# First full version of a two-layer CIN recommender tower: table gathers, three-way bf16 split, software-pipelined spread/multiply/contract over 16 chunks with register-driven loops, and MLP tail

A Trainium2 kernel in raw Bass, reviewed for correctness before it was run.

## The reference

~~~python
import numpy as np
import jax
import jax.numpy as jnp
def _softmax(x, axis=-1):
    return jax.nn.softmax(x, axis=axis)
def _gelu(x):
    return jax.nn.gelu(x, approximate=True)
def _silu(x):
    return jax.nn.silu(x)
def _sigmoid(x):
    return jax.nn.sigmoid(x)
def _layernorm(x, axis=-1, eps=1e-05):
    m = jnp.mean(x, axis=axis, keepdims=True)
    v = jnp.var(x, axis=axis, keepdims=True)
    return (x - m) / jnp.sqrt(v + eps)
def _scatter_add(tgt, idx, src, axis=0):
    return tgt.at[idx].add(src)
def _segment_sum(src, seg, n):
    return jax.ops.segment_sum(src, seg, n)
kernel_name = 'mk_dlrm_tower_d1_rec_r8_845043'
def setup_inputs(seed: int=0):
    np.random.seed(seed)
    _w = jnp.asarray
    def _rec_inputs():
        import jax
        import jax.numpy as jnp
        _tk = jax.random.key(seed)
        dense_ctx = jax.random.normal(jax.random.fold_in(_tk, 190), (512, 16), jnp.float32)
        ids = jnp.stack([jax.random.randint(jax.random.fold_in(_tk, 200 + f), (512,), 0, v, jnp.int32) for f, v in enumerate([1000, 1000, 1250, 1000, 1000, 125000, 125000, 1000, 1000, 125000, 12500, 125000, 1250, 1000, 12500, 1000, 1250, 125000, 12500, 125000, 1000, 1000, 1000, 1000, 1000, 1000, 1000, 125000, 1000, 12500, 1250, 1000, 125000, 1000, 1250, 125000, 12500, 1250, 1250])], axis=1)
        tbl_0 = 0.05 * jax.random.normal(jax.random.fold_in(_tk, 500 + 0), (1000, 16), jnp.float32)
        tbl_1 = 0.05 * jax.random.normal(jax.random.fold_in(_tk, 500 + 1), (1000, 16), jnp.float32)
        tbl_2 = 0.05 * jax.random.normal(jax.random.fold_in(_tk, 500 + 2), (1250, 16), jnp.float32)
        tbl_3 = 0.05 * jax.random.normal(jax.random.fold_in(_tk, 500 + 3), (1000, 16), jnp.float32)
        tbl_4 = 0.05 * jax.random.normal(jax.random.fold_in(_tk, 500 + 4), (1000, 16), jnp.float32)
        tbl_5 = 0.05 * jax.random.normal(jax.random.fold_in(_tk, 500 + 5), (125000, 16), jnp.float32)
        tbl_6 = 0.05 * jax.random.normal(jax.random.fold_in(_tk, 500 + 6), (125000, 16), jnp.float32)
        tbl_7 = 0.05 * jax.random.normal(jax.random.fold_in(_tk, 500 + 7), (1000, 16), jnp.float32)
        tbl_8 = 0.05 * jax.random.normal(jax.random.fold_in(_tk, 500 + 8), (1000, 16), jnp.float32)
        tbl_9 = 0.05 * jax.random.normal(jax.random.fold_in(_tk, 500 + 9), (125000, 16), jnp.float32)
        tbl_10 = 0.05 * jax.random.normal(jax.random.fold_in(_tk, 500 + 10), (12500, 16), jnp.float32)
        tbl_11 = 0.05 * jax.random.normal(jax.random.fold_in(_tk, 500 + 11), (125000, 16), jnp.float32)
        tbl_12 = 0.05 * jax.random.normal(jax.random.fold_in(_tk, 500 + 12), (1250, 16), jnp.float32)
        tbl_13 = 0.05 * jax.random.normal(jax.random.fold_in(_tk, 500 + 13), (1000, 16), jnp.float32)
        tbl_14 = 0.05 * jax.random.normal(jax.random.fold_in(_tk, 500 + 14), (12500, 16), jnp.float32)
        tbl_15 = 0.05 * jax.random.normal(jax.random.fold_in(_tk, 500 + 15), (1000, 16), jnp.float32)
        tbl_16 = 0.05 * jax.random.normal(jax.random.fold_in(_tk, 500 + 16), (1250, 16), jnp.float32)
        tbl_17 = 0.05 * jax.random.normal(jax.random.fold_in(_tk, 500 + 17), (125000, 16), jnp.float32)
        tbl_18 = 0.05 * jax.random.normal(jax.random.fold_in(_tk, 500 + 18), (12500, 16), jnp.float32)
        tbl_19 = 0.05 * jax.random.normal(jax.random.fold_in(_tk, 500 + 19), (125000, 16), jnp.float32)
        tbl_20 = 0.05 * jax.random.normal(jax.random.fold_in(_tk, 500 + 20), (1000, 16), jnp.float32)
        tbl_21 = 0.05 * jax.random.normal(jax.random.fold_in(_tk, 500 + 21), (1000, 16), jnp.float32)
        tbl_22 = 0.05 * jax.random.normal(jax.random.fold_in(_tk, 500 + 22), (1000, 16), jnp.float32)
        tbl_23 = 0.05 * jax.random.normal(jax.random.fold_in(_tk, 500 + 23), (1000, 16), jnp.float32)
        tbl_24 = 0.05 * jax.random.normal(jax.random.fold_in(_tk, 500 + 24), (1000, 16), jnp.float32)
        tbl_25 = 0.05 * jax.random.normal(jax.random.fold_in(_tk, 500 + 25), (1000, 16), jnp.float32)
        tbl_26 = 0.05 * jax.random.normal(jax.random.fold_in(_tk, 500 + 26), (1000, 16), jnp.float32)
        tbl_27 = 0.05 * jax.random.normal(jax.random.fold_in(_tk, 500 + 27), (125000, 16), jnp.float32)
        tbl_28 = 0.05 * jax.random.normal(jax.random.fold_in(_tk, 500 + 28), (1000, 16), jnp.float32)
        tbl_29 = 0.05 * jax.random.normal(jax.random.fold_in(_tk, 500 + 29), (12500, 16), jnp.float32)
        tbl_30 = 0.05 * jax.random.normal(jax.random.fold_in(_tk, 500 + 30), (1250, 16), jnp.float32)
        tbl_31 = 0.05 * jax.random.normal(jax.random.fold_in(_tk, 500 + 31), (1000, 16), jnp.float32)
        tbl_32 = 0.05 * jax.random.normal(jax.random.fold_in(_tk, 500 + 32), (125000, 16), jnp.float32)
        tbl_33 = 0.05 * jax.random.normal(jax.random.fold_in(_tk, 500 + 33), (1000, 16), jnp.float32)
        tbl_34 = 0.05 * jax.random.normal(jax.random.fold_in(_tk, 500 + 34), (1250, 16), jnp.float32)
        tbl_35 = 0.05 * jax.random.normal(jax.random.fold_in(_tk, 500 + 35), (125000, 16), jnp.float32)
        tbl_36 = 0.05 * jax.random.normal(jax.random.fold_in(_tk, 500 + 36), (12500, 16), jnp.float32)
        tbl_37 = 0.05 * jax.random.normal(jax.random.fold_in(_tk, 500 + 37), (1250, 16), jnp.float32)
        tbl_38 = 0.05 * jax.random.normal(jax.random.fold_in(_tk, 500 + 38), (1250, 16), jnp.float32)
        _rk = jax.random.fold_in(_tk, 7)
        W_top1 = 0.0693375 * jax.random.normal(jax.random.fold_in(_tk, 801), (208, 512), jnp.float32)
        W_top2 = 0.0441942 * jax.random.normal(jax.random.fold_in(_tk, 802), (512, 256), jnp.float32)
        W_top3 = 0.0625 * jax.random.normal(jax.random.fold_in(_tk, 803), (256, 1), jnp.float32)
        b_top1 = jnp.zeros((512,), jnp.float32)
        b_top2 = jnp.zeros((256,), jnp.float32)
        return (dense_ctx, ids, tbl_0, tbl_1, tbl_2, tbl_3, tbl_4, tbl_5, tbl_6, tbl_7, tbl_8, tbl_9, tbl_10, tbl_11, tbl_12, tbl_13, tbl_14, tbl_15, tbl_16, tbl_17, tbl_18, tbl_19, tbl_20, tbl_21, tbl_22, tbl_23, tbl_24, tbl_25, tbl_26, tbl_27, tbl_28, tbl_29, tbl_30, tbl_31, tbl_32, tbl_33, tbl_34, tbl_35, tbl_36, tbl_37, tbl_38, W_top1, b_top1, W_top2, b_top2, W_top3)
    dense_ctx, ids, tbl_0, tbl_1, tbl_2, tbl_3, tbl_4, tbl_5, tbl_6, tbl_7, tbl_8, tbl_9, tbl_10, tbl_11, tbl_12, tbl_13, tbl_14, tbl_15, tbl_16, tbl_17, tbl_18, tbl_19, tbl_20, tbl_21, tbl_22, tbl_23, tbl_24, tbl_25, tbl_26, tbl_27, tbl_28, tbl_29, tbl_30, tbl_31, tbl_32, tbl_33, tbl_34, tbl_35, tbl_36, tbl_37, tbl_38, W_top1, b_top1, W_top2, b_top2, W_top3 = _rec_inputs()
    def _L0_rec_setup():
        import jax, jax.numpy as jnp
        import numpy as np
        key = jax.random.key(seed)
        k1, k2, k3 = jax.random.split(key, 3)
        B, F0, D = (1024, 39, 16)
        L = 128
        hash_x = jax.random.normal(k1, (B, F0, D), dtype=jnp.float32)
        W0 = jax.random.normal(k2, (F0 * F0, L), dtype=jnp.float32) * 0.05
        W1 = jax.random.normal(k3, (F0 * (L // 2), L), dtype=jnp.float32) * 0.05
        return {'hash_x': hash_x, 'W0': W0, 'W1': W1}
    _L0_rec_all = _L0_rec_setup()
    _L0_rec_in = {k: v for k, v in _L0_rec_all.items() if k in ('W0', 'W1')}
    del _L0_rec_all
    return {'dense_ctx': dense_ctx, 'ids': ids, 'tbl_0': tbl_0, 'tbl_1': tbl_1, 'tbl_2': tbl_2, 'tbl_3': tbl_3, 'tbl_4': tbl_4, 'tbl_5': tbl_5, 'tbl_6': tbl_6, 'tbl_7': tbl_7, 'tbl_8': tbl_8, 'tbl_9': tbl_9, 'tbl_10': tbl_10, 'tbl_11': tbl_11, 'tbl_12': tbl_12, 'tbl_13': tbl_13, 'tbl_14': tbl_14, 'tbl_15': tbl_15, 'tbl_16': tbl_16, 'tbl_17': tbl_17, 'tbl_18': tbl_18, 'tbl_19': tbl_19, 'tbl_20': tbl_20, 'tbl_21': tbl_21, 'tbl_22': tbl_22, 'tbl_23': tbl_23, 'tbl_24': tbl_24, 'tbl_25': tbl_25, 'tbl_26': tbl_26, 'tbl_27': tbl_27, 'tbl_28': tbl_28, 'tbl_29': tbl_29, 'tbl_30': tbl_30, 'tbl_31': tbl_31, 'tbl_32': tbl_32, 'tbl_33': tbl_33, 'tbl_34': tbl_34, 'tbl_35': tbl_35, 'tbl_36': tbl_36, 'tbl_37': tbl_37, 'tbl_38': tbl_38, 'W_top1': W_top1, 'b_top1': b_top1, 'W_top2': W_top2, 'b_top2': b_top2, 'W_top3': W_top3, 'L0_rec_W0': _L0_rec_in['W0'], 'L0_rec_W1': _L0_rec_in['W1']}
def reference(dense_ctx, ids, tbl_0, tbl_1, tbl_2, tbl_3, tbl_4, tbl_5, tbl_6, tbl_7, tbl_8, tbl_9, tbl_10, tbl_11, tbl_12, tbl_13, tbl_14, tbl_15, tbl_16, tbl_17, tbl_18, tbl_19, tbl_20, tbl_21, tbl_22, tbl_23, tbl_24, tbl_25, tbl_26, tbl_27, tbl_28, tbl_29, tbl_30, tbl_31, tbl_32, tbl_33, tbl_34, tbl_35, tbl_36, tbl_37, tbl_38, W_top1, b_top1, W_top2, b_top2, W_top3, L0_rec_W0, L0_rec_W1):
    import jax
    import jax.numpy as jnp
    def _L0_rec_ref(hash_x, W0, W1):
        import jax, jax.numpy as jnp
        import numpy as np
        x0 = hash_x
        B, F0, D = x0.shape
        L = W0.shape[1]
        z0 = jnp.einsum('bid,bjd->bdij', x0, x0).reshape(B, D, F0 * F0)
        cur0 = jax.nn.relu(jnp.einsum('bdk,kl->bld', z0, W0))
        next_h, direct0 = jnp.split(cur0, 2, axis=1)
        Fk = next_h.shape[1]
        z1 = jnp.einsum('bid,bjd->bdij', x0, next_h).reshape(B, D, F0 * Fk)
        cur1 = jax.nn.relu(jnp.einsum('bdk,kl->bld', z1, W1))
        result = jnp.concatenate([direct0, cur1], axis=1)
        return jnp.sum(result, axis=-1)
    e = jnp.stack([tbl_0[ids[:, 0]], tbl_1[ids[:, 1]], tbl_2[ids[:, 2]], tbl_3[ids[:, 3]], tbl_4[ids[:, 4]], tbl_5[ids[:, 5]], tbl_6[ids[:, 6]], tbl_7[ids[:, 7]], tbl_8[ids[:, 8]], tbl_9[ids[:, 9]], tbl_10[ids[:, 10]], tbl_11[ids[:, 11]], tbl_12[ids[:, 12]], tbl_13[ids[:, 13]], tbl_14[ids[:, 14]], tbl_15[ids[:, 15]], tbl_16[ids[:, 16]], tbl_17[ids[:, 17]], tbl_18[ids[:, 18]], tbl_19[ids[:, 19]], tbl_20[ids[:, 20]], tbl_21[ids[:, 21]], tbl_22[ids[:, 22]], tbl_23[ids[:, 23]], tbl_24[ids[:, 24]], tbl_25[ids[:, 25]], tbl_26[ids[:, 26]], tbl_27[ids[:, 27]], tbl_28[ids[:, 28]], tbl_29[ids[:, 29]], tbl_30[ids[:, 30]], tbl_31[ids[:, 31]], tbl_32[ids[:, 32]], tbl_33[ids[:, 33]], tbl_34[ids[:, 34]], tbl_35[ids[:, 35]], tbl_36[ids[:, 36]], tbl_37[ids[:, 37]], tbl_38[ids[:, 38]]], axis=1)
    z = _L0_rec_ref(e, L0_rec_W0, L0_rec_W1)
    z = z.reshape(z.shape[0], -1)
    h = jnp.concatenate([z, dense_ctx], axis=1)
    h = jnp.maximum(h @ W_top1 + b_top1, 0.0)
    h = jnp.maximum(h @ W_top2 + b_top2, 0.0)
    y = h @ W_top3
    return y
_drawn_inputs = setup_inputs
def setup_inputs(seed=0):
    import zlib
    import numpy as np
    out = dict(_drawn_inputs(seed))
    spreads = {'b_top1': (0.0, 0.8), 'b_top2': (0.0, 0.453)}
    factors = {'tbl_0': 8.0,
     'tbl_1': 8.0,
     'tbl_2': 8.0,
     'tbl_3': 8.0,
     'tbl_4': 8.0,
     'tbl_5': 8.0,
     'tbl_6': 8.0,
     'tbl_7': 8.0,
     'tbl_8': 8.0,
     'tbl_9': 8.0,
     'tbl_10': 8.0,
     'tbl_11': 8.0,
     'tbl_12': 8.0,
     'tbl_13': 8.0,
     'tbl_14': 8.0,
     'tbl_15': 8.0,
     'tbl_16': 8.0,
     'tbl_17': 8.0,
     'tbl_18': 8.0,
     'tbl_19': 8.0,
     'tbl_20': 8.0,
     'tbl_21': 8.0,
     'tbl_22': 8.0,
     'tbl_23': 8.0,
     'tbl_24': 8.0,
     'tbl_25': 8.0,
     'tbl_26': 8.0,
     'tbl_27': 8.0,
     'tbl_28': 8.0,
     'tbl_29': 8.0,
     'tbl_30': 8.0,
     'tbl_31': 8.0,
     'tbl_32': 8.0,
     'tbl_33': 8.0,
     'tbl_34': 8.0,
     'tbl_35': 8.0,
     'tbl_36': 8.0,
     'tbl_37': 8.0,
     'tbl_38': 8.0,
     'L0_rec_W1': 8.0}
    for name, (base, spread) in spreads.items():
        noise = np.random.default_rng([zlib.crc32(name.encode()), seed]).standard_normal(out[name].shape)
        drawn = base * np.exp(spread * noise) if base else spread * noise
        out[name] = jnp.asarray(drawn.astype(out[name].dtype))
    for name, factor in factors.items():
        out[name] = (out[name] * factor).astype(out[name].dtype)
    return out
~~~

## The kernel

A first version; none has passed the check yet.

The kernel gathers 39 embeddings per sample and splits each fp32 value into three bf16 parts. It transposes them on TensorE and uses 0/1 spread matmuls to lay out the factors of every pairwise product, which VectorE multiplies and TensorE contracts with the weights. Layer 0 uses symmetry, taking 20 cyclic shifts with W0[ij]+W0[ji] instead of all 39×39 pairs. Each step runs layer 0 of chunk c+1 beside layer 1 of chunk c, over a four-bank PSUM ring with hand-placed semaphores and a four-way unrolled hardware loop. The MLP tail then runs once over all 512 samples.

~~~python
from contextlib import ExitStack
import numpy as np
import concourse.bass as bass
from concourse import mybir
ALU = mybir.AluOpType
ACT = mybir.ActivationFunctionType
F32 = mybir.dt.float32
BF16 = mybir.dt.bfloat16
I32 = mybir.dt.int32
AX_X = mybir.AxisListType.X
P = 128
F = 39
D = 16
B = 512
NF1 = 64
L = 128
PARTS = 3
XR = PARTS * F
BT = B // P
DC = 4
NC = DC * P
Q = D // DC
CH = BT * Q
SHIFTS = F // 2 + 1
T0 = -(-SHIFTS // 3)
T1 = -(-F // 2)
K0 = [F * min(3, SHIFTS - 3 * g) for g in range(T0)]
K1 = [NF1 * min(2, F - 2 * t) for t in range(T1)]
RING = 4
AHEAD = RING - 1
PER = T0 + T1
ITEMS = 1 + PER
H1, H2 = 512, 256
M1, M2 = H1 // P, H2 // P
DENSE = 16
T_AT = 10
CUR1_SUM_AT, DIRECT_SUM_AT = 3, T0 + 3
UNROLL = Q
LOOPS = (CH - 2) // UNROLL
assert ITEMS % RING == 0 and (1 + T0) % RING == 0
def spread_matrix():
    cols = [[p % F for p in range(XR)]]
    cols += [[(p % F + 3 * g + p // F) % F for p in range(K0[g])] for g in range(T0)]
    cols += [[2 * t + p // NF1 for p in range(K1[t])] for t in range(T1)]
    m = np.zeros((XR, 1 + T0 + T1, P), np.float32)
    for c, picks in enumerate(cols):
        for p, i in enumerate(picks):
            m[i::F, c, p] = 1.0
    return m
def tower(nc, ids, dense_t, tables, spread_c, ident_c, w0a, w0b, w1, wt1, b1, wt2, b2, wt3, out):
    with ExitStack() as ctx:
        def sb(name, shape, dt=F32):
            return ctx.enter_context(nc.sbuf_tensor(name, shape, dt))
        def bank(name):
            return ctx.enter_context(nc.psum_tensor(name, [P, NC], F32))
        def sem(name):
            return ctx.enter_context(nc.semaphore(name))
        ids_sb = sb("ids_sb", [P, BT * F], I32)
        spread = sb("spread", [XR, 1 + T0 + T1, P], BF16)
        ident = sb("ident", [P, P], BF16)
        w0_ij = sb("w0_ij", [XR, T0, L])
        w0_ji = sb("w0_ji", [XR, T0, L])
        w0_sum = sb("w0_sum", [XR, T0, L])
        w1_sb = sb("w1_sb", [P, T1, L])
        wt1_a = sb("wt1_a", [P, H1])
        wt1_b = sb("wt1_b", [P, H1])
        wt2_sb = sb("wt2_sb", [P, M1, H2])
        wt3_sb = sb("wt3_sb", [P, M2])
        b1_sb = sb("b1_sb", [P, M1])
        b2_sb = sb("b2_sb", [P, M2])
        e = sb("e", [P, BT, F * D])
        rest = sb("rest", [P, D, F])
        parts = sb("parts", [P, BT * D, PARTS, F], BF16)
        xp = sb("xp", [XR, Q, NC], BF16)
        x3 = sb("x3", [XR, NC])
        hh = sb("hh", [P, 2, NC])
        prod = sb("prod", [P, RING, NC])
        direct = sb("direct", [P, NC])
        cur1 = sb("cur1", [P, NC])
        direct_q = sb("direct_q", [P, CH, P])
        cur1_q = sb("cur1_q", [P, CH, P])
        zin_a = sb("zin_a", [P, B])
        zin_b = sb("zin_b", [P, B])
        h1_sb = sb("h1_sb", [P, M1, B])
        h2_sb = sb("h2_sb", [P, M2, B])
        y_sb = sb("y_sb", [1, B])
        ring = [bank(f"ring{r}") for r in range(RING)]
        acc0 = bank("acc0")
        acc1 = bank("acc1")
        xt_ps = bank("xt_ps")
        y_ps = bank("y_ps")
        ids_in = sem("ids_in")
        spread_in = sem("spread_in")
        ident_in = sem("ident_in")
        w0_in = sem("w0_in")
        w1_in = sem("w1_in")
        mlp_in = sem("mlp_in")
        gathered = [sem(f"gathered{t}") for t in range(BT)]
        split_step = sem("split_step")
        zeroed = sem("zeroed")
        w0_ready = sem("w0_ready")
        transposed = sem("transposed")
        xp_ready = sem("xp_ready")
        x3_spread = sem("x3_spread")
        x3_ready = sem("x3_ready")
        spread_done = sem("spread_done")
        prod_ready = sem("prod_ready")
        contracted = sem("contracted")
        h_ready = sem("h_ready")
        cur1_ready = sem("cur1_ready")
        direct_summed = sem("direct_summed")
        cur1_summed = sem("cur1_summed")
        zin_step = sem("zin_step")
        h1_mm = sem("h1_mm")
        h1_ready = sem("h1_ready")
        h2_mm = sem("h2_mm")
        h2_ready = sem("h2_ready")
        y_mm = sem("y_mm")
        y_ready = sem("y_ready")
        stored = sem("stored")
        block = ctx.enter_context(nc.Block())
        FIRST, LAST = (0, -1), (0, CH - 1)
        def chunk(c, more=0):
            return c[0] * UNROLL + (c[1] + more)
        def at(c, where):
            return isinstance(c[0], int) and c == where
        def made(c, k):
            if at(c, FIRST):
                return k
            return c[0] * (UNROLL * PER) + (T0 + c[1] * PER + k - (T0 if at(c, LAST) else 0))
        def products(c):
            return range(T0) if at(c, FIRST) else range(T0, PER) if at(c, LAST) else range(PER)
        def items(c):
            return ([] if at(c, LAST) else [0]) + [k + 1 for k in products(c)]
        def run_steps(engine, step):
            step((0, 0), (0, 1))
            with engine.Fori(0, LOOPS) as i:
                for r in range(1, 1 + UNROLL):
                    step((i, r), (i, r + 1))
            for c in range(1 + LOOPS * UNROLL, CH):
                step((0, c), (0, c + 1) if c + 1 < CH else None)
        def known_after(c, n):
            return not isinstance(c[0], int) or c[1] + n < CH
        @block.sync
        def _(sp):
            sp.dma_start(ids_sb[:, :], ids).then_inc(ids_in, 16)
            sp.dma_start(ident[:, :], ident_c).then_inc(ident_in, 16)
            sp.dma_start(spread[:, :, :], spread_c).then_inc(spread_in, 16)
            sp.dma_start(w0_ij[:, :, :], w0a).then_inc(w0_in, 16)
            sp.dma_start(w0_ji[:, :, :], w0b).then_inc(w0_in, 16)
            whole = F * NF1 // P
            sp.dma_start(w1_sb[:, 0:whole, :],
                         w1[0:whole * P, :].rearrange("(t p) l -> p t l", p=P)).then_inc(w1_in, 16)
            sp.dma_start(w1_sb[0:K1[-1], whole, :], w1[whole * P:, :]).then_inc(w1_in, 16)
            sp.wait_ge(zeroed, 2)
            sp.dma_start(wt1_a[0:DENSE, :], wt1[NF1 + L:, :]).then_inc(mlp_in, 16)
            sp.dma_start(wt1_a[NF1:P, :], wt1[0:NF1, :]).then_inc(mlp_in, 16)
            sp.dma_start(wt1_b[:, :], wt1[NF1:NF1 + L, :]).then_inc(mlp_in, 16)
            sp.dma_start(zin_a[0:DENSE, :], dense_t).then_inc(mlp_in, 16)
            sp.dma_start(wt2_sb[:, :, :], wt2.rearrange("(m p) n -> p m n", p=P)).then_inc(mlp_in, 16)
            sp.dma_start(wt3_sb[:, :], wt3).then_inc(mlp_in, 16)
            sp.dma_start(b1_sb[:, :], b1).then_inc(mlp_in, 16)
            sp.dma_start(b2_sb[:, :], b2).then_inc(mlp_in, 16)
            sp.wait_ge(y_ready, 1)
            sp.dma_start(out, y_sb[:, :]).then_inc(stored, 16)
            sp.wait_ge(stored, 16)
        MLP_IN = 8 * 16
        @block.gpsimd
        def _(pool):
            def gather(t):
                for f in range(F):
                    pool.indirect_dma_start(
                        out=e[:, t, f * D:(f + 1) * D], out_offset=None, in_=tables[f],
                        in_offset=bass.IndirectOffsetOnAxis(
                            ap=ids_sb[:, t * F + f:t * F + f + 1], axis=0),
                    ).then_inc(gathered[t], 16)
            def split(t):
                x = e[:, t, :].rearrange("p (i d) -> p d i", d=D)
                part = [parts[:, t * D:(t + 1) * D, k, :] for k in range(PARTS)]
                pool.wait_ge(gathered[t], 16 * F)
                nc.gpsimd.tensor_copy(part[0], x).then_inc(split_step, 1)
                pool.wait_ge(split_step, 4 * t + 1)
                nc.gpsimd.tensor_tensor(rest[:, :, :], x, part[0], ALU.subtract).then_inc(split_step, 1)
                pool.wait_ge(split_step, 4 * t + 2)
                nc.gpsimd.tensor_copy(part[1], rest[:, :, :]).then_inc(split_step, 1)
                pool.wait_ge(split_step, 4 * t + 3)
                nc.gpsimd.tensor_tensor(part[2], rest[:, :, :], part[1], ALU.subtract).then_inc(split_step, 1)
                pool.wait_ge(split_step, 4 * t + 4)
            pool.wait_ge(ids_in, 16)
            for t in range(BT):
                gather(t)
                split(t)
        @block.tensor
        def _(pe):
            def transpose(c, more):
                n = chunk(c, more)
                pe.wait_ge(split_step, c[0] * 4 + ((c[1] + more) // Q * 4 + 4))
                if not at(c, FIRST) or more != 1:
                    pe.wait_ge(xp_ready, n)
                for j in range(DC):
                    lhs = parts[:, bass.ds(n * DC + j, 1), :, :].rearrange("p a k i -> p (a k i)")
                    last = nc.tensor.matmul(xt_ps[0:XR, j * P:(j + 1) * P], lhs, ident[:, :],
                                            start=True, stop=True)
                last.then_inc(transposed, 1)
            def spread_x(c, item):
                if item == 0:
                    pe.wait_ge(xp_ready, chunk(c, 2))
                if item == RING:
                    pe.wait_ge(x3_ready, chunk(c, 2))
                m = XR if item == 0 else (K0 + K1)[item - 1]
                slot = (c[1] + 1 if item <= T0 else c[1]) % Q
                nc.tensor.matmul(ring[item % RING][0:m, :], spread[:, item, 0:m], xp[:, slot, :],
                                 start=True, stop=True).then_inc(x3_spread if item == 0 else spread_done, 1)
            def contract(c, k):
                if k == 0 and not at(c, FIRST):
                    pe.wait_ge(h_ready, chunk(c, 1))
                if k == T0 and not at(c, (0, 0)):
                    pe.wait_ge(cur1_ready, chunk(c))
                pe.wait_ge(prod_ready, made(c, k + 1))
                z = prod[:, (k + 1) % RING, :]
                if k < T0:
                    ins = nc.tensor.matmul(acc0[:, :], w0_sum[0:K0[k], k, :], z[0:K0[k], :],
                                           start=(k == 0), stop=(k == T0 - 1))
                else:
                    t = k - T0
                    ins = nc.tensor.matmul(acc1[:, :], w1_sb[0:K1[t], t, :], z[0:K1[t], :],
                                           start=(t == 0), stop=(t == T1 - 1))
                ins.then_inc(contracted, 1)
            def step(c, following):
                now = [(c, m) for m in items(c)]
                stream = now + ([(following, m) for m in items(following)[:AHEAD]] if following else [])
                for at, (_, item) in enumerate(now):
                    if at + AHEAD < len(stream):
                        spread_x(*stream[at + AHEAD])
                    if item > 0:
                        contract(c, item - 1)
                    if item == T_AT and known_after(c, 2):
                        transpose(c, 2)
            pe.wait_ge(ident_in, 16)
            transpose(FIRST, 1)
            pe.wait_ge(spread_in, 16)
            for m in items(FIRST)[:AHEAD]:
                spread_x(FIRST, m)
            transpose(FIRST, 2)
            pe.wait_ge(w0_ready, 1)
            pe.wait_ge(w1_in, 32)
            step(FIRST, (0, 0))
            run_steps(pe, step)
            pe.wait_ge(mlp_in, MLP_IN)
            pe.wait_ge(zin_step, 2)
            for m in range(M1):
                cols = slice(m * P, (m + 1) * P)
                nc.tensor.matmul(ring[m][:, :], wt1_a[:, cols], zin_a[:, :], start=True, stop=False)
                nc.tensor.matmul(ring[m][:, :], wt1_b[:, cols], zin_b[:, :],
                                 start=False, stop=True).then_inc(h1_mm, 1)
            for k in range(M1):
                pe.wait_ge(h1_ready, k + 1)
                for m in range(M2):
                    last = nc.tensor.matmul((acc0, acc1)[m][:, :], wt2_sb[:, k, m * P:(m + 1) * P],
                                            h1_sb[:, k, :], start=(k == 0), stop=(k == M1 - 1))
                    if k == M1 - 1:
                        last.then_inc(h2_mm, 1)
            for m in range(M2):
                pe.wait_ge(h2_ready, m + 1)
                last = nc.tensor.matmul(y_ps[0:1, :], wt3_sb[:, m:m + 1], h2_sb[:, m, :],
                                        start=(m == 0), stop=(m == M2 - 1))
            last.then_inc(y_mm, 1)
        @block.scalar
        def _(act):
            def take_xp(c, more):
                act.wait_ge(transposed, chunk(c, more + 1))
                nc.scalar.activation(xp[:, (c[1] + more) % Q, :], xt_ps[0:XR, :],
                                     ACT.Copy).then_inc(xp_ready, 1)
            def take_x3(c, more):
                act.wait_ge(x3_spread, chunk(c, more + 1))
                nc.scalar.activation(x3[:, :], ring[0][0:XR, :], ACT.Copy).then_inc(x3_ready, 1)
            def take_h(c):
                act.wait_ge(contracted, made(c, T0))
                h = hh[:, (c[1] + 1) % 2, :]
                nc.scalar.activation(h[0:NF1, :], acc0[0:NF1, :], ACT.Relu)
                nc.scalar.activation(h[NF1:P, :], acc0[0:NF1, :], ACT.Relu)
                nc.scalar.activation(direct[NF1:P, :], acc0[NF1:P, :], ACT.Relu).then_inc(h_ready, 1)
            def step(c, following):
                if known_after(c, 1):
                    take_h(c)
                if known_after(c, 2):
                    take_xp(c, 2)
                    take_x3(c, 2)
                act.wait_ge(contracted, made(c, PER))
                nc.scalar.activation(cur1[:, :], acc1[:, :], ACT.Relu).then_inc(cur1_ready, 1)
            take_xp(FIRST, 1)
            take_x3(FIRST, 1)
            take_xp(FIRST, 2)
            take_h(FIRST)
            take_x3(FIRST, 2)
            run_steps(act, step)
            act.wait_ge(mlp_in, MLP_IN)
            for m in range(M1):
                act.wait_ge(h1_mm, m + 1)
                nc.scalar.activation(h1_sb[:, m, :], ring[m][:, :], ACT.Relu,
                                     bias=b1_sb[:, m:m + 1]).then_inc(h1_ready, 1)
            for m in range(M2):
                act.wait_ge(h2_mm, m + 1)
                nc.scalar.activation(h2_sb[:, m, :], (acc0, acc1)[m][:, :], ACT.Relu,
                                     bias=b2_sb[:, m:m + 1]).then_inc(h2_ready, 1)
            act.wait_ge(y_mm, 1)
            nc.scalar.activation(y_sb[:, :], y_ps[0:1, :], ACT.Copy).then_inc(y_ready, 1)
        @block.vector
        def _(dve):
            def product(c, k):
                if k == 0:
                    dve.wait_ge(x3_ready, chunk(c, 2))
                if k == T0:
                    dve.wait_ge(h_ready, chunk(c, 1))
                dve.wait_ge(spread_done, made(c, k + 1))
                since = RING - 1 if 0 < k + 1 < RING else RING
                if not (isinstance(c[0], int) and made(c, k) < since):
                    dve.wait_ge(contracted, made(c, k + 1 - since))
                item = k + 1
                m = (K0 + K1)[k]
                other = x3 if k < T0 else hh[:, c[1] % 2, :]
                nc.vector.tensor_tensor(prod[0:m, item % RING, :], ring[item % RING][0:m, :],
                                        other[0:m, :], ALU.mult).then_inc(prod_ready, 1)
            def sum_direct(c):
                dve.wait_ge(h_ready, chunk(c, 2))
                n = chunk(c, 1)
                nc.vector.tensor_reduce(direct_q[NF1:P, bass.ds(n, 1), :].rearrange("p a b -> p (a b)"),
                                        direct[NF1:P, :].rearrange("p (d b) -> p b d", d=DC),
                                        AX_X, ALU.add).then_inc(direct_summed, 1)
            def sum_cur1(c, more):
                dve.wait_ge(cur1_ready, chunk(c, more + 1))
                n = chunk(c, more)
                nc.vector.tensor_reduce(cur1_q[:, bass.ds(n, 1), :].rearrange("p a b -> p (a b)"),
                                        cur1[:, :].rearrange("p (d b) -> p b d", d=DC),
                                        AX_X, ALU.add).then_inc(cur1_summed, 1)
            def step(c, following):
                for k in products(c):
                    product(c, k)
                    if at(c, FIRST):
                        continue
                    if k == (CUR1_SUM_AT if not at(c, LAST) else T0) and not at(c, (0, 0)):
                        sum_cur1(c, -1)
                    if k == DIRECT_SUM_AT and not at(c, LAST):
                        sum_direct(c)
            nc.vector.memset(wt1_a[:, :], 0.0).then_inc(zeroed, 1)
            nc.vector.memset(zin_a[:, :], 0.0).then_inc(zeroed, 1)
            dve.wait_ge(w0_in, 32)
            nc.vector.tensor_tensor(w0_sum[:, :, :], w0_ij[:, :, :], w0_ji[:, :, :],
                                    ALU.add).then_inc(w0_ready, 1)
            step(FIRST, None)
            sum_direct(FIRST)
            run_steps(dve, step)
            sum_cur1(LAST, 0)
            dve.wait_ge(direct_summed, CH)
            dve.wait_ge(cur1_summed, CH)
            dve.wait_ge(mlp_in, MLP_IN)
            nc.vector.tensor_reduce(zin_a[NF1:P, :].rearrange("p (t b) -> p t b", t=BT),
                                    direct_q[NF1:P, :, :].rearrange("p (t q) b -> p t b q", t=BT),
                                    AX_X, ALU.add).then_inc(zin_step, 1)
            nc.vector.tensor_reduce(zin_b[:, :].rearrange("p (t b) -> p t b", t=BT),
                                    cur1_q[:, :, :].rearrange("p (t q) b -> p t b q", t=BT),
                                    AX_X, ALU.add).then_inc(zin_step, 1)
def layer0_rows():
    ij = np.full((XR, T0), -1)
    ji = np.full((XR, T0), -1)
    for g in range(T0):
        for p in range(K0[g]):
            i, s = p % F, 3 * g + p // F
            j = (i + s) % F
            ij[p, g] = i * F + j
            ji[p, g] = j * F + i if s else -1
    return ij, ji
def kernel(**inputs):
    import ml_dtypes
    import concourse.bacc as bacc
    from concourse.bass_utils import run_bass_kernel_spmd
    a = {k: np.ascontiguousarray(v) for k, v in inputs.items()}
    w0 = np.concatenate([a["L0_rec_W0"], np.zeros((1, L), np.float32)])
    ij, ji = layer0_rows()
    arrays = {
        "ids": np.ascontiguousarray(a["ids"].reshape(BT, P, F).transpose(1, 0, 2)).reshape(P, BT * F),
        "dense_t": np.ascontiguousarray(a["dense_ctx"].T),
        **{f"tbl_{f}": a[f"tbl_{f}"] for f in range(F)},
        "spread_c": spread_matrix().astype(ml_dtypes.bfloat16),
        "ident_c": np.eye(P, dtype=ml_dtypes.bfloat16),
        "w0a": w0[ij],
        "w0b": w0[ji],
        "w1": a["L0_rec_W1"],
        "wt1": a["W_top1"],
        "b1": np.ascontiguousarray(a["b_top1"].reshape(M1, P).T),
        "wt2": a["W_top2"],
        "b2": np.ascontiguousarray(a["b_top2"].reshape(M2, P).T),
        "wt3": np.ascontiguousarray(a["W_top3"].reshape(M2, P).T),
    }
    nc = bacc.Bacc("TRN2", target_bir_lowering=False, num_devices=1)
    t = {k: nc.dram_tensor(k, v.shape, mybir.dt.from_np(v.dtype), kind="ExternalInput").ap()
         for k, v in arrays.items()}
    out = nc.dram_tensor("y", (1, B), F32, kind="ExternalOutput").ap()
    tower(nc, t["ids"], t["dense_t"], [t[f"tbl_{f}"] for f in range(F)], t["spread_c"], t["ident_c"],
          t["w0a"], t["w0b"], t["w1"], t["wt1"], t["b1"], t["wt2"], t["b2"], t["wt3"], out)
    r = run_bass_kernel_spmd(nc, [arrays], core_ids=[0])
    return r.results[0]["y"].reshape(B, 1)
~~~

## The check

The check is the build for the chip, then a run in the instruction-level simulator with its race detector on. The run must end, and the outputs must be finite and agree with the reference within bounds. The ways it can end:

A. it passes
B. a data race: two accesses to the same memory (SBUF, PSUM or DRAM) that nothing orders, a PSUM bank conflict among them
C. a semaphore race: a wait that different increments can meet, or an increment or clear that is not ordered with a wait and can change what the wait sees
D. deadlock or hang: instructions wait on each other for ever, whether the build finds the cycle, the simulator stops, or the run times out
E. NaN or inf turns up in an output or on the way
F. wrong values: finite, but they differ from the reference by more than the check allows
G. a read of memory that was never written or still holds another tile's data, or an access out of bounds
H. the build refuses the kernel: no space, an operand or instruction that the hardware rules do not allow, or a check of the builder such as low-precision accumulation
I. the chip stops the program with an error

## The review, before the run

Constants: T0=7, T1=20, PER=27, CH=16, LOOPS=3. The steps are FIRST (-1), 0, the loop over 1..12, then 13, 14 and 15.

**PSUM ring.** `spread_x(*stream[at + AHEAD])` writes the bank of item at-1, whose `contract` has already waited on `prod_ready`. Item 0 has no product, and its reader is ACT. `if item == RING: pe.wait_ge(x3_ready, chunk(c, 2))` covers that case. Sequences 4→0 (after FIRST), 24→0 and 24→8 (into LAST) all return to bank 0 in phase. Safe.

**prod slots.** Item 1 reuses the slot of item 25, three products earlier, so `since`=3. Item 4 waits for more than it needs, with no cycle. In step 0 with k=0 the wait is contracted ≥ 5, which is exactly FIRST's item 5. For LAST with k=7, `made(c, 4)`=409, which covers item 24 of step 14. Safe.

**acc0, acc1, xt_ps.** Reuse waits on `h_ready` ≥ c+1, `cur1_ready` ≥ c and `xp_ready` ≥ n respectively. The four transposes share a bank, each with `start=True`. Only written-bits are cleared and nothing accumulates there. Safe.

**x3.** ACT overwrites it after `x3_spread` ≥ c+3. PE issues that spread after contracting item 24 of step c, so products 0..6 have finished reading. Safe.

**hh, direct, cur1.** ACT rewrites `hh` and `direct` only after contracted ≥ made(c,7). That implies step c's early products, which follow `sum_direct` of step c-1 on VectorE. `cur1` waits for made(c,27), after `sum_cur1(c, -1)`. `take_h` increments once for three activations, which relies on in-order completion on ScalarE. The Trainium skill's PSUM page calls that queue strict FIFO.

**xp.** The slot of chunk c-2 is rewritten in step c after made(c,7) contracts. Its last read was in step c-2. Safe.

**Counts.** `xp_ready`, `x3_ready`, `h_ready`, `cur1_ready`, `direct_summed` and `cur1_summed` each reach 16. `contracted` ends at 7+15·27+20=432. DMA totals are 32, 32, 8·16 and 39·16. Every shared DMA semaphore is awaited only at its full total, so no partial count is ambiguous.

**Cycles.** In step c ACT takes h, xp, x3, then cur1. PE supplies contract 6, the transpose at item 10, the next item 0 at position 25, then contract 26, in the same order. VectorE's `sum_direct` after k=10 needs only contract 6. No cycle was found.

**Loop phases.** Four chunks per trip keep `% Q` and `% 2` valid on the static part. `(i, 5)` as lookahead matches the next trip's `(i+1, 1)`, and the last trip leads into 13.

**Same-engine RAW.** The GpSimd split waits on `split_step` between instructions. The final reduces wait for `direct_summed` and `cur1_summed`.

**Layout.** 39·19 pairs plus the diagonal cover the symmetric product once; index -1 picks the appended zero row. W1 row 128t+p is i=2t+p//64, j=p%64, which matches the spread columns and the duplicated `hh`. `next_h` is acc0[0:64] and direct is the rest. Weight rows 0:64, 64:192 and 192:208 match the concatenation. Rows 16:64 of `wt1_a` and `zin_a` are zeroed before the DMAs through `zeroed`.

**Uninitialised memory.** The unused half of `direct_q`, rows 64.. of the last W1 tile, and `prod` rows above m are never read.

**Space and operands.** Eight banks of 2 KiB fill PSUM exactly. SBUF is about 122 KB per partition. VectorE takes one PSUM input per product. All moving sizes are ≤512.

**Numerics.** The three bf16 parts rebuild about 24 bits. All contractions are fp32.

The place that deserves least trust is the register-driven loop: dozens of `wait_ge` values of the form i·108+const and `bass.ds` offsets inside matmul and reduce operands. The builder must accept and allocate these. Next is the single increment of `take_h`.

A 0.72, B 0.06, C 0.03, D 0.04, E 0.01, F 0.04, G 0.02, H 0.07, I 0.01

Forecast: A

## The result

The version passed the check.

## Why

The version passed, so the ordering, counts and values held under the race detector and the comparison. No other try or ablation is shown. The account below is traced from the code, and every slip named is not run.

**PSUM ring.** `spread_x(*stream[at + AHEAD])` with `AHEAD = RING - 1` refills the bank of position at-1. The `contract` there has already waited on `prod_ready`, so VectorE has read that bank. Item 0 has no product and ACT reads it instead, so item 4 waits for `x3_ready`. The streams have 8, 28 and 20 items for FIRST, the middle steps and LAST, so the bank phase survives every boundary; the `assert` guards the first two lengths. With `AHEAD = RING`, PE would write a bank whose product might still be pending.

**Reuse of `x3`.** In a middle step, item 0 of the next step is spread at position 25, after the contracts up to item 24. In FIRST it goes out at position 5, when only items 1 to 4 have been contracted, so products for items 5 to 7 may still be reading `x3`. The guard there is ACT's code order: `take_h(FIRST)` stands before `take_x3(FIRST, 2)`, and `take_h` waits for contracted ≥ 7. Swapping the two calls would let ACT overwrite `x3` under VectorE.

The opposite neighbour matters too. `take_xp(FIRST, 2)` stands before `take_h(FIRST)`. On PE, position 5 waits for `xp_ready` ≥ 2 and comes before the contracts of items 5 to 7. If `take_h` came first on ACT, it would hold ACT for those contracts while PE waited for the copy behind it: a deadlock.

**`prod` slots.** A middle step makes 27 products, not a multiple of four, so item 1 follows item 25 in slot 1 at a distance of three. `since = RING - 1 if 0 < k + 1 < RING else RING` gives that. In step 0, k=0 waits for 7+1-3 = 5, which is FIRST's item 5. In LAST, k=7 waits for 409, the count after item 24 of step 14. A flat `since = RING` would wait one too few for items 1 to 3.

**Accumulators and their copies.** PE restarts `acc0` only at `h_ready` ≥ c+1 and `acc1` at `cur1_ready` ≥ c. `direct` and `cur1` are rewritten after contracts that depend on VectorE products placed behind `sum_direct` and `sum_cur1` in VectorE's order. `hh` has two buffers, `xp` four.

**Loop arithmetic.** `chunk` and `made` put the trip number only in the multiples of 4 and 108. The parts left for `% Q` and `% 2` are Python constants, and four chunks per trip keep both periods. Three trips cover chunks 1 to 12, and the look-ahead `(i, r + 1)` of the last trip reaches chunk 13. `contracted` ends at 7 + 15·27 + 20 = 432.

**Values.** Shifts 0 to 19 of 39 fields give the diagonal plus 741 distinct pairs. `ji[p, g] = j * F + i if s else -1` keeps the diagonal from counting twice. Three bf16 parts keep the gathered fp32 values close through the 0/1 matmuls.

The result does not say which waits are necessary, since some exceed what reuse needs. It also gives no margin of the numerical error.

## On a chip

The pass does not show that one increment after three ScalarE activations in `take_h` is enough on silicon: the Trainium skill's PSUM page calls that queue strict FIFO, but the VectorE page measured stale same-engine reads on the chip, and nothing shown measures this ScalarE case. The chip's own error in the fp32 matmuls and activations, and its run time, are also not shown.

## The review in hindsight

The forecast was right. What decided it was the counting at the irregular ends: the 8-, 28- and 20-item streams, `since`=3, the wait of 5 in step 0 and of 409 in LAST, and the total of 432.

One argument is flawed. For `x3` the review says "PE issues that spread after contracting item 24 of step c, so products 0..6 have finished reading. Safe." That is true of the middle steps only. In FIRST the next item 0 is spread at position 5, before the contracts of items 5 to 7, so that reasoning leaves an open overwrite. The line that closes it is ACT's prologue order, `take_h(FIRST)` before `take_x3(FIRST, 2)`. The same order stands inside `step`, but there the spread at position 25 already comes after the contracts of the products that read `x3`. The conclusion stood, but the prologue was not traced there as it was for `prod`. The cycle check likewise describes step c and not the prologue, where `take_xp(FIRST, 2)` has to precede `take_h(FIRST)`.

## What to carry to other kernels

In a software-pipelined kernel with hand-placed semaphores, work out each reuse again for the prologue and the last step; a distance that protects a buffer in the steady state may be shorter there, and the code order of one engine may be the only guard. Where the items per trip are not a multiple of the buffer count, compute the reuse distance at the wrap and check the wait with real numbers. In a register-driven unrolled loop, confirm that the unroll factor is a multiple of every buffer period and that the look-ahead of the last trip lands on the first step after the loop.
